# A change to a kernel

A Trainium2 kernel in raw Bass. Each change is traced through the code before it is run; then its result is given, and at the end why.

## The inputs

From the reference program:

~~~python
kernel_name = 'mk_early_fusion_d1_tok_img768_r4_1a9aac'
~~~

The reference program's inputs, by name, type and shape:

~~~text
x: float32 [2, 3, 64, 64]
txt: float32 [2, 128, 192]
L0_tok_W0: float32 [64, 48]
L0_tok_b0: float32 [64]
L0_tok_W1: float32 [64, 192]
L0_tok_b1: float32 [64]
L0_tok_W2: float32 [64, 768]
L0_tok_b2: float32 [64]
L0_tok_Wf: float32 [192, 192]
L0_tok_bf: float32 [192]
L0_tok_idx0: int32 [4096]
L0_tok_idx1: int32 [1024]
L0_tok_idx2: int32 [256]
L0_attn_w_qkv: float32 [192, 576]
L0_attn_b_qkv: float32 [576]
L0_attn_w_out: float32 [192, 192]
L0_attn_b_out: float32 [192]
L0_ffn_w_router: float32 [4, 192]
L0_ffn_gamma1: float32 [192]
L0_ffn_beta1: float32 [192]
L0_ffn_w1: float32 [1344, 192]
L0_ffn_b1: float32 [1344]
L0_ffn_w2: float32 [384, 960]
L0_ffn_b2: float32 [384]
~~~

## The kernel

This version passes the check below. Parts that the changes do not touch are left out, as marked.

~~~python
from contextlib import ExitStack
import numpy as np
import concourse.bass as bass
from concourse import mybir
F32 = mybir.dt.float32
F32R = mybir.dt.float32r
BF16 = mybir.dt.bfloat16
U32 = mybir.dt.uint32
ALU = mybir.AluOpType
ACT = mybir.ActivationFunctionType
AX_X = mybir.AxisListType.X
P = 128
B = 2
IMG = 64
CH = 3
GP = 16
EMBED = 64
D = 192
# ... lines 19 to 21 left out
SEQ = IMG_TOK + TXT_TOK
TOK = B * SEQ
NT = TOK // P
TB = SEQ // P
H = 12
HD = D // H
SLOT = 64
PAIRS = H // 2
HEADS = B * H
GROUP = 4
GROUPS = HEADS // GROUP
STEPS = HEADS // 2
AHEAD = 4
LAST = STEPS + 1
PROBS = 8
VS = 32
RING = 3
# ... lines 39 to 44 stand in the diff
CAP = SEQ // 2
ORDER = (2, 5, 0, 3, 1, 4)
BLOCKS = [0, 24, 48, 96, 192]
KC = MT + 2
SMALL = 512 + E * P + D + 1
def constants():
    def interp(n_in):
        pos = np.clip((np.arange(IMG_TOK) + 0.5) * (n_in / IMG_TOK) - 0.5, 0, n_in - 1)
        i0 = np.floor(pos).astype(int)
        i1 = np.minimum(i0 + 1, n_in - 1)
# ... lines 55 to 68 left out
    at = 512 + E * P
# ... lines 70 to 96 left out
def output_due(step):
    return (step - 3) // 2 if step % 2 == 1 and 3 <= step <= STEPS + 1 else None
def turn_order():
    order = [("in", t) for t in range(NT)] + [("A0", t) for t in range(TB)]
# ... lines 101 to 107 stand in the diff
    use_at = [{u: n for n, u in enumerate(uses[layer])} for layer in range(2)]
    turn_at = {u: n for n, u in enumerate(turn_order())}
    with ExitStack() as ctx:
        def sb(name, shape, dt=F32):
            return ctx.enter_context(nc.sbuf_tensor(name, shape, dt))
        def sem(name):
            return ctx.enter_context(nc.semaphore(name))
        psum = ctx.enter_context(nc.psum_tensor("psum", [P, 8, 512], F32))
        wide_sb = sb("wide_sb", [P, P + 512 + 16])
        small_sb = sb("small_sb", [P, SMALL])
        eye = wide_sb[:, 0:P]
        interp1 = wide_sb[:, P:P + 512]
        interp2 = small_sb[0:32, 0:512]
        eye_bf = sb("eye_bf", [P, P], BF16)
        pick_col = sb("pick_col", [P, 15], BF16)
        spread = sb("spread", [3 * E, E, P], BF16)
        masks = sb("masks", [E, D + 1], BF16)
# ... lines 125 to 136 stand in the diff
        wout_b = sb("wout_b", [D2 + 1, D])
        wr_a = sb("wr_a", [P, E])
        wr_b = sb("wr_b", [D2, E])
# ... lines 140 to 142 left out
        fc1_b = sb("fc1_b", [D2 + 1, MLP])
        fc2_sb = sb("fc2_sb", [P, KC, D])
        gelu = sb("gelu", [P, MT, TOK])
# ... lines 146 to 153 stand in the diff
        turned2 = sb("turned2", [96, 8, B, 16])
        level1 = sb("level1", [P, EMBED])
        level2 = sb("level2", [32, EMBED])
        levels = gelu[0:EMBED, 0:2, :].rearrange("p c n -> p (c n)").rearrange("p (l n) -> p l n", l=3)
        fc2_b = gelu[:, 4:MT, :].rearrange("p c n -> p (c n)").rearrange("p (c d) -> p c d", c=KC)
        hid = sb("hid", [P, NT, D])
        xn = sb("xn", [P, NT, D])
        stats = sb("stats", [P, NT, 6])
        mv = sb("mv", [P, NT, 2])
        var_eps = sb("var_eps", [P, NT])
        rstd = sb("rstd", [P, NT])
        half = sb("half", [P, NT])
        x_a = sb("x_a", [P, TOK])
        x_b = sb("x_b", [D2 + 1, TOK])
        nat_q = sb("nat_q", [P, 2, H, SLOT])
        nat_k = sb("nat_k", [P, 2, H, SLOT])
        q_t = sb("q_t", [P, PAIRS, TOK], F32R)
        k_t = sb("k_t", [P, PAIRS, TOK], F32R)
        v_sb = sb("v_sb", [P, NT, H, VS])
# ... lines 173 to 204 left out
        in_tok = sem("in_tok")
# ... lines 206 to 210 left out
        got1 = sem("got1")
        got2 = sem("got2")
        got0 = [sem(f"got0_{part}") for part in range(2)]
# ... lines 214 to 219 stand in the diff
        dve_done = sem("dve_done")
        mv_ready = sem("mv_ready")
        rstd_ready = sem("rstd_ready")
        xn_ready = sem("xn_ready")
        y_ready = sem("y_ready")
        pe_turn = sem("pe_turn")
        turned = sem("turned")
        qkv_done = sem("qkv_done")
        high_ready = sem("high_ready")
        low_ready = sem("low_ready")
        stack_psum = sem("stack_psum")
        stack_ready = sem("stack_ready")
        stack_ready_v = sem("stack_ready_v")
# ... lines 233 to 258 left out
        hin_ready = sem("hin_ready")
# ... lines 260 to 266 left out
        fc2_done = sem("fc2_done")
        z_ready = sem("z_ready")
        stored = sem("stored")
        block = ctx.enter_context(nc.Block())
        def tile_count(layer, pair, i, a):
            return (layer * STEPS + pair) * 2 * TB + 2 * i + a + 1
        @block.sync
        def _(sp):
            sp.dma_start(ix1[:], idx1).then_inc(in_idx, 16)
            sp.dma_start(ix2[:], idx2).then_inc(in_idx, 16)
            sp.dma_start(ix0[:], idx0).then_inc(in_idx, 16)
            for b in range(B):
                sp.dma_start(hid[:, TB * b + TB - 1, :], txt[b]).then_inc(in_txt, 16)
            sp.dma_start(wide_sb[:], wide).then_inc(in_wide, 16)
# ... lines 281 to 289 stand in the diff
            sp.dma_start(wr_b[:], wr[P:]).then_inc(in_out, 16)
            sp.dma_start(gb_a[:], gb[0:P]).then_inc(in_out, 16)
            sp.dma_start(gb_b[:], gb[P:]).then_inc(in_out, 16)
            sp.dma_start(fc1_a[:], fc1[0:P, 0:MLP]).then_inc(in_fc1, 16)
            sp.dma_start(fc1_b[:], fc1[P:, 0:MLP]).then_inc(in_fc1, 16)
            for half, dst in enumerate((fc2_sb, fc2_b)):
                cols = slice(half * D, (half + 1) * D)
                sp.dma_start(dst[:, 0:KC - 1, :], fc2[0:(KC - 1) * P, cols].rearrange("(c p) d -> p c d", p=P)).then_inc(in_fc2, 16)
                sp.dma_start(dst[0:D2 + 1, KC - 1, :], fc2[(KC - 1) * P:, cols]).then_inc(in_fc2, 16)
            sp.wait_ge(qkv_done, NT)
            sp.dma_start(wqkv_a[:], fc1[0:P, MLP:]).then_inc(in_qkv, 16)
            sp.dma_start(wqkv_b[:], fc1[P:, MLP:]).then_inc(in_qkv, 16)
            for layer in range(2):
                for g in range(GROUPS):
                    sp.wait_ge(rows_ready, layer * GROUPS + g + 1)
# ... lines 305 to 308 left out
            for t in range(NT):
                b, p = divmod(t, TB)
                sp.wait_ge(z_ready, t + 1)
                sp.dma_start(out[b, p * P:(p + 1) * P, :], z[:, t, :]).then_inc(stored, 16)
            sp.wait_ge(stored, 16 * NT)
        @block.gpsimd
        def _(pool):
            pool.wait_ge(in_idx, 48)
            def gather(dst, rows, index, done):
                nc.gpsimd.indirect_dma_start(
                    out=dst, out_offset=None, in_=rows,
                    in_offset=bass.IndirectOffsetOnAxis(ap=index, axis=0)).then_inc(done, 16)
            def root(n, tiles):
                pool.wait_ge(mv_ready, n + 1)
# ... lines 323 to 334 stand in the diff
                    pool.wait_ge(weight_ready, B)
                    for t in range(NT):
                        pool.wait_ge(mlp_copied, t + 1)
                        pool.tensor_tensor(mlp[:, t, :], mlp[:, t, :], weight_d[:, t, :], ALU.mult).then_inc(mlp_weighted, 1)
                        pool.wait_ge(mlp_weighted, t + 1)
                        pool.tensor_tensor(acc[:, t, :], acc[:, t, :], mlp[:, t, :], ALU.add).then_inc(mlp_added, 1)
                if layer == 0:
                    root(3, slice(0, TB))
                    root(4, slice(0, TB))
                if layer == 0:
                    root(5, slice(TB, NT))
                    root(6, slice(TB, NT))
        @block.tensor
        def _(pe):
            mm = nc.tensor.matmul
            def coarse_levels():
# ... lines 351 to 356 stand in the diff
                last.then_inc(pe_tok, 1)
                pe.wait_ge(apart, 2)
                for b in range(B):
                    last = nc.tensor.transpose(psum[0:96, 1, b * P:(b + 1) * P], own2[:, b].rearrange("p j c -> p (j c)"), eye)
                last.then_inc(pe_tok, 1)
                pe.wait_ge(ev_tok, 1)
                for jh in range(2):
                    last = mm(psum[:, 2, 0:EMBED], turned1[:, jh].rearrange("p b g -> p (b g)"), w1_sb[:, jh, :],
                              start=jh == 0, stop=jh == 1)
                last.then_inc(pe_tok, 1)
                pe.wait_ge(ev_tok, 2)
                for jh in range(8):
                    last = mm(psum[0:32, 3, 0:EMBED], turned2[:, jh].rearrange("p b g -> p (b g)"), w2_sb[:, jh, :],
                              start=jh == 0, stop=jh == 7)
                last.then_inc(pe_tok, 1)
                pe.wait_ge(ev_tok, 3)
# ... lines 373 to 448 stand in the diff
                            if f == 0:
# ... lines 450 to 458 stand in the diff
                pe.wait_ge(gelu_ready, B * MT)
                for c in range(MT):
                    last = mm(psum[:, bank, 0:D], gelu[:, c, t * P:(t + 1) * P], fc2_sb[:, c, :],
                              start=c == 0, stop=c == MT - 1)
                last.then_inc(mlp_done, 1)
            def turn_next(src, kind, t):
                n = turn_at[kind, t]
                if kind == "X":
                    pe.wait_ge(xn_ready, NT + t + 1)
                if kind == "Y":
                    pe.wait_ge(y_ready, t + 1)
                if n - 3 >= turn_at["A0", 0]:
                    pe.wait_ge(turned, n - 2)
                turn(src, t, 3 + n % 3, pe_turn)
            def logits(b):
                for t in range(b * TB, (b + 1) * TB):
                    pe.wait_ge(turned, turn_at["X", t] + 1)
                    tok = slice(t * P, (t + 1) * P)
# ... lines 477 to 509 left out
            def feed_forward_up(b, f):
                n = b * MT + f
                pe.wait_ge(hin_ready, b + 1)
                if n >= 2:
                    pe.wait_ge(gelu_ready, n - 1)
                tok = slice(b * SEQ, (b + 1) * SEQ)
# ... lines 516 to 518 left out
            def attention(layer):
                def free_ring_bank(use):
# ... lines 521 to 528 left out
                    elif before[0] == "T":
                        pe.wait_ge(turned, turn_at[f"A{layer}", before[1]] + 1)
# ... lines 531 to 535 left out
                        pe.wait_ge(rows_ready, layer * GROUPS + before[1] + 1)
                def scores_for_max(pair, qt):
                    b, p = divmod(pair, PAIRS)
# ... lines 539 to 546 stand in the diff
                def turn_maxima(g):
                    free_ring_bank(("M", g))
                    pe.wait_ge(max_ready, tile_count(layer, 2 * g + 1, TB - 1, 1))
                    for qt in range(TB):
                        last = nc.tensor.transpose(psum[0:GROUP, bank_of[layer]["M", g], qt * P:(qt + 1) * P],
                                                   neg_max[:, g % 3, qt, :], eye)
                    last.then_inc(rows_psum, 1)
                def scores_for_exp(pair, kt):
                    b, p = divmod(pair, PAIRS)
                    if pair % 2 == 0 and kt == 0:
                        pe.wait_ge(rows_in[layer][pair // 2], 16 * GROUP // 2)
# ... lines 558 to 581 left out
                def project_output(t, bank):
                    w_a, w_b, done = ((wout_a[:], wout_b[:], proj_done),
                                      (fc2_sb[:, MT, :], fc2_sb[0:D2 + 1, MT + 1, :], fc2_done))[layer]
                    tok = slice(t * P, (t + 1) * P)
                    pe.wait_ge(turned, turn_at[f"A{layer}", t] + 1)
                    mm(psum[:, bank, 0:D], att_a[:, tok], w_a, start=True, stop=False)
                    mm(psum[:, bank, 0:D], att_b[:, tok], w_b, start=False, stop=True).then_inc(done, 1)
                pe.wait_ge(stack_ready, 2 * NT * (layer + 1))
                pe.wait_ge(stack_ready_v, NT * (layer + 1))
                for step in range(-AHEAD, LAST + 1):
# ... lines 592 to 608 left out
                    if 0 <= t < TB:
                        free_ring_bank(("T", t))
                        pe.wait_ge(norm_ready, layer * GROUPS + GROUPS // B)
# ... lines 612 to 616 left out
                if layer == 0:
                    for t in range(TB):
                        turn_next(xn, "X", t)
# ... lines 620 to 624 left out
                for t in range(TB, NT):
                    if t + 1 < NT:
                        turn_next(att, f"A{layer}", t + 1)
                    if t >= TB + 2:
                        pe.wait_ge((hid_ready, z_ready)[layer], t - 1)
# ... lines 630 to 641 stand in the diff
            pe.wait_ge(hid_ready, NT)
            spread_gates(0)
            for n in range(E * TB):
                count(0, n)
            for t in range(TB, NT):
                turn_next(xn, "X", t)
            logits(1)
            pe.wait_ge(gate_all_ready, E)
            for n in range(8):
                keep_clock(0)
# ... lines 652 to 656 left out
            pe.wait_ge(turned, turn_at["Y", NT - 1] + 1)
            for f in range(MT):
# ... lines 659 to 661 left out
                if f == 1:
                    spread_gates(1)
                if f >= MT - E:
# ... lines 665 to 688 stand in the diff
                act.wait_ge(pe_turn, turn_at[kind, t] + 1)
                act.activation(dst_a[:, tok], psum[:, bank, 0:P], ACT.Copy)
                act.activation(dst_b[0:D2, tok], psum[0:D2, bank, P:2 * P], ACT.Copy).then_inc(turned, 1)
            def copy_expert_input(t):
                tok = slice(t * P, (t + 1) * P)
                n = turn_at["Y", t]
                act.wait_ge(pe_turn, n + 1)
                act.activation(x_a[:, tok], psum[:, 3 + n % 3, 0:P], ACT.Identity, scale=gb_a[:, 0:1], bias=gb_a[:, 1:2])
                act.activation(x_b[0:D2, tok], psum[0:D2, 3 + n % 3, P:2 * P], ACT.Identity,
                               scale=gb_b[:, 0:1], bias=gb_b[:, 1:2]).then_inc(turned, 1)
# ... lines 699 to 702 left out
            def copy_gate_rows(b):
                act.wait_ge(parts_psum, b + 1)
                act.activation(gate_rows[:, b * TB:(b + 1) * TB],
                               psum[0:3 * E, 7, 0:TB * P // 2].bitcast(BF16).rearrange("p (t b) -> p t b", b=P),
                               ACT.Copy).then_inc(gate_rows_ready, 1)
            def copy_gate_all(b):
                for e in range(E):
                    act.wait_ge(spread_done, b * E + e + 1)
                    act.activation(gate_all[:, b, e, :], psum[:, e % 2, 0:SEQ], ACT.Copy).then_inc(gate_all_ready, 1)
# ... lines 712 to 715 left out
            def stacks(layer, t):
                tile = ORDER[t] if layer == 0 else t
                for u in (0, 2):
                    n = 3 * (layer * NT + t) + u
                    act.wait_ge(stack_psum, n + 1)
# ... lines 721 to 749 stand in the diff
                        if 0 <= step < STEPS:
                            for a in range(2):
                                n = tile_count(layer, step, i, a) - 1
# ... lines 753 to 756 left out
                                act.activation(prob[:, head % PROBS, i, :], psum[:, 3 + n % 4, 0:SEQ], ACT.Exp,
                                               scale=float(HD) ** -0.5).then_inc(exp_ready, 1)
                        if i == 0 and maxima_due(step) is not None:
# ... lines 760 to 765 left out
                            act.activation(max_row[:, g % 2, :], psum[0:GROUP, bank_of[layer]["M", g], 0:SEQ],
                                           ACT.Copy).then_inc(rows_ready, 1)
                        if i == 0 and output_due(step) is not None:
                            g = output_due(step)
                            act.wait_ge(av_done, layer * GROUPS + g + 1)
                            act.activation(out_t[:, g % 2, :], psum[0:GROUP * VS, 7, 0:SEQ], ACT.Copy).then_inc(out_t_ready, 1)
                    if layer == 1 and 0 <= step + AHEAD < NT:
                        t = step + AHEAD
                        act.wait_ge(mlp_done, t + 1)
                        act.activation(mlp[:, t, :], psum[:, bank_of[layer]["F", t], 0:D], ACT.Copy).then_inc(mlp_copied, 1)
                    t = step - TURN_STEP
                    if 0 <= t < TB:
                        copy_turned(f"A{layer}", t, bank_of[layer]["T", t], att_a, att_b)
                if layer == 0:
                    for t in range(TB):
                        copy_turned("X", t, 3 + turn_at["X", t] % 3, xf_a, xf_b)
                    for t in range(TB):
                        copy_expert_input(t)
                    exp_logits(0)
# ... lines 785 to 796 stand in the diff
            for t in range(TB, NT):
                copy_turned("X", t, 3 + turn_at["X", t] % 3, xf_a, xf_b)
            for t in range(TB, NT):
                copy_expert_input(t)
            exp_logits(1)
            for f in range(MT):
                gelus(0, f)
                if f == 0:
# ... lines 805 to 811 stand in the diff
            chain = [0]
            def link(instruction):
                chain[0] += 1
                instruction.then_inc(dve_done, 1)
                dve.wait_ge(dve_done, chain[0])
            dve.memset(half[:], -0.5)
            def add_halves():
                dve.wait_ge(in_fc2, 64)
# ... lines 820 to 845 stand in the diff
                    dve.tensor_scalar(dst[:, t, :], src[:, t, :], mv[:, t, 0:1], rstd[:, t:t + 1],
                                      ALU.subtract, ALU.mult).then_inc(ready, 1)
            def add_residual(t, bank):
                dve.wait_ge(proj_done, t + 1)
                dve.tensor_tensor(hid[:, t, :], psum[:, bank, 0:D], hid[:, t, :], ALU.add).then_inc(hid_ready, 1)
            def second_norm(b):
                tiles = range(b * TB, (b + 1) * TB)
                normalised(3 + 2 * b, hid, xn, xn_ready, tiles)
                dve.wait_ge(xn_ready, NT + (b + 1) * TB)
                dve.tensor_tensor(acc[:, b * TB:(b + 1) * TB], hid[:, b * TB:(b + 1) * TB], xn[:, b * TB:(b + 1) * TB], ALU.add)
                moments(xn, 1e-6, tiles)
            def form_output(t, bank):
                dve.wait_ge(fc2_done, t + 1)
                link(dve.tensor_tensor(z[:, t, :], psum[:, bank, 0:D], weight_d[:, t, :], ALU.mult))
                dve.tensor_tensor(z[:, t, :], z[:, t, :], acc[:, t, :], ALU.add).then_inc(z_ready, 1)
            def middle_stack(layer, t):
                tile = ORDER[t] if layer == 0 else t
                n = 3 * (layer * NT + t) + 1
                dve.wait_ge(stack_psum, n + 1)
                for dst, pair, i in ((q_t, 4, 0), (k_t, 0, 2)):
# ... lines 866 to 880 stand in the diff
            def attention(layer):
                def normalise(g):
                    b, h0 = divmod(g * GROUP, H)
# ... lines 884 to 886 left out
                    o = psum[:, bank_of[layer]["O", g], 0:TB * P].rearrange("p (q h d) -> p q h d", q=TB, h=GROUP)
                    link(dve.reciprocal(den[:, g % 2], o[:, :, :, HD]))
                    dst = att[:, TB * b:TB * (b + 1), h0 * HD:(h0 + GROUP) * HD].rearrange("p q (h d) -> p q h d", h=GROUP)
                    dve.tensor_tensor(dst, o[:, :, :, 0:HD],
                                      den[:, g % 2].rearrange("p q (h o) -> p q h o", o=1).to_broadcast([P, TB, GROUP, HD]),
                                      ALU.mult).then_inc(norm_ready, 1)
                for step in range(-AHEAD, LAST + 1):
                    pair = step + AHEAD
                    for i in range(TB):
                        if pair < STEPS:
                            g, half_of = divmod(pair, 2)
                            for a in range(2):
                                dve.wait_ge(s1_done, tile_count(layer, pair, i, a))
# ... lines 900 to 922 left out
            dve.memset(nat_k[:], 1.0).then_inc(consts_ready, 1)
            dve.memset(v_sb[:, 0:TB], 0.0)
            normalised(0, hid, xn, xn_ready, range(2, NT, TB))
            dve.memset(v_sb[:, TB:NT], 0.0).then_inc(v_zeroed, 1)
# ... lines 927 to 929 left out
            dve.wait_ge(in_tok, 112)
# ... lines 931 to 936 left out
            dve.tensor_copy(own1[:], gat1[:].rearrange("p j (b c) -> p b j c", b=B)).then_inc(apart, 1)
            dve.wait_ge(got2, 2 * 16)
            dve.tensor_copy(own2[:], gat2[:].rearrange("p j (b c) -> p b j c", b=B)).then_inc(apart, 1)
            dve.wait_ge(pe_tok, 1)
            dve.tensor_copy(turned1[:], psum[0:96, 0, 0:B * P].rearrange("p (b j g) -> p j b g", b=B, j=2)).then_inc(ev_tok, 1)
            dve.wait_ge(pe_tok, 2)
            dve.tensor_copy(turned2[:], psum[0:96, 1, 0:B * P].rearrange("p (b j g) -> p j b g", b=B, j=8)).then_inc(ev_tok, 1)
            dve.wait_ge(pe_tok, 3)
            dve.tensor_copy(level1[:], psum[:, 2, 0:EMBED]).then_inc(ev_tok, 1)
# ... lines 946 to 954 stand in the diff
                tiles = slice(b * TB, (b + 1) * TB)
                g, total = gate[:, tiles], gsum[:, tiles]
                wide_of = lambda one: one.rearrange("p (t o) -> p t o", o=1).to_broadcast([P, TB, E])
                dve.wait_ge(logits_done, b + 1)
                logits = psum[:, 6 + b, b * TB * E:(b + 1) * TB * E].rearrange("p (t e) -> p t e", e=E)
                link(dve.tensor_reduce(top[:, tiles], logits, AX_X, ALU.max))
                dve.tensor_tensor(g, logits, wide_of(top[:, tiles]), ALU.subtract).then_inc(logits_in, 1)
                dve.wait_ge(exp4_ready, b + 1)
                link(dve.tensor_reduce(total, g, AX_X, ALU.add))
                link(dve.reciprocal(total, total))
# ... lines 965 to 969 left out
                dve.tensor_copy(part[:, tiles, 2, :], rest[:, tiles, 1, :]).then_inc(parts_ready, 1)
# ... lines 971 to 991 left out
            def expert_input(b, bank):
                tok = slice(b * SEQ, (b + 1) * SEQ)
                dve.wait_ge(turned, turn_at["Y", (b + 1) * TB - 1] + 1)
                dve.wait_ge(coef_psum, b + 1)
                dve.tensor_tensor(x_a[:, tok], x_a[:, tok], psum[:, bank, 0:SEQ], ALU.mult)
                dve.tensor_tensor(x_b[:, tok], x_b[:, tok], psum[0:D2 + 1, bank + 1, 0:SEQ], ALU.mult).then_inc(hin_ready, 1)
            def output_weights(b):
                tiles = slice(b * TB, (b + 1) * TB)
# ... lines 1000 to 1029 left out
def kernel(x, txt, L0_tok_W0, L0_tok_b0, L0_tok_W1, L0_tok_b1, L0_tok_W2, L0_tok_b2, L0_tok_Wf, L0_tok_bf,
# ... lines 1031 to 1034 left out
    a = {k: np.asarray(v) for k, v in locals().items() if k not in ("bacc", "run_bass_kernel_spmd")}
    x = a["x"]
    def patches(p):
        h = IMG // p
        t = x.reshape(B, CH, h, p, h, p).transpose(2, 4, 0, 3, 5, 1)
        return t.reshape(h * h, B * p * p * CH)
    def index(name, shape, order):
# ... lines 1042 to 1059 stand in the diff
        "wr": a["L0_ffn_w_router"].T,
        "gb": np.stack([a["L0_ffn_gamma1"], a["L0_ffn_beta1"]], axis=1),
        "fc1": bias(a["L0_ffn_w1"].T, a["L0_ffn_b1"]),
        "fc2": bias(a["L0_ffn_w2"].T, a["L0_ffn_b2"]),
        "wide": wide, "small": small,
    }
    arrays = {k: np.ascontiguousarray(v) for k, v in arrays.items()}
    nc = bacc.Bacc("TRN2", target_bir_lowering=False, num_devices=1)
    args = [nc.dram_tensor(k, v.shape, mybir.dt.from_np(v.dtype), kind="ExternalInput").ap() for k, v in arrays.items()]
    out = nc.dram_tensor("out", (B, SEQ, D), F32, kind="ExternalOutput").ap()
# ... lines 1070 to 1072 left out
~~~

## The check

Each version is built for the chip and then run in the instruction-level simulator with its race detector on. The run must end, and the outputs must be finite and agree with the reference within bounds. A version can fail by a data race, a semaphore race, a deadlock, NaN or inf, wrong values, a read of memory that it has not written, or a refusal by the build. The simulator fills memory that was never written with NaN and refuses most reads of bytes that still belong to an earlier tile.

## Change 1, to the kernel above

~~~diff
--- before.py
+++ after.py
@@ -39,6 +39,7 @@
 TURN_STEP = STEPS // 2 + 2
 LN2_STEP = STEPS
 LN3_STEP = STEPS + 1
+ROOT_FIRST = 28
 MLP = 4 * D
 MT = MLP // P
 E = 4
@@ -101,7 +102,7 @@
     order += [("X", t) for t in range(TB)] + [("Y", t) for t in range(TB)] + [("A0", t) for t in range(TB, NT)]
     order += [("X", t) for t in range(TB, NT)] + [("Y", t) for t in range(TB, NT)]
     return order + [("A1", t) for t in range(NT)]
-def early_fusion(nc, rows0, rows1, rows2, idx0, idx1, idx2, w0, w1, w2, tok_bias, wf, bf, txt,
+def early_fusion(nc, rows0, rows1, rows2, idx0, idx1, idx2, w0, w1, w2, b0, tok_bias, wf, txt,
                  wqkv, wout, wr, gb, fc1, fc2, wide, small, out):
     uses = [ring_uses(layer) for layer in range(2)]
     bank_of = [{u: n % RING for n, u in enumerate(uses[layer])} for layer in range(2)]
@@ -125,12 +126,13 @@
         ix0 = sb("ix0", [P, 32], U32)
         ix1 = sb("ix1", [P, 8], U32)
         ix2 = sb("ix2", [P, 2], U32)
-        w0_sb = sb("w0_sb", [48, EMBED])
+        w0_sb = sb("w0_sb", [EMBED, B, 96])
+        w0f = sb("w0f", [96, B, D])
+        b0_sb = sb("b0_sb", [EMBED + 1, P])
         w1_sb = sb("w1_sb", [96, 2, EMBED])
         w2_sb = sb("w2_sb", [96, 8, EMBED])
         tok_bias_sb = sb("tok_bias_sb", [EMBED, 3])
-        wf_sb = sb("wf_sb", [EMBED, 3, D])
-        bf_sb = sb("bf_sb", [P, D])
+        wf_sb = sb("wf_sb", [EMBED + 1, 3, D])
         wqkv_a = sb("wqkv_a", [P, 3 * D])
         wqkv_b = sb("wqkv_b", [D2 + 1, 3 * D])
         wout_a = sb("wout_a", [P, D])
@@ -146,8 +148,7 @@
         gat0 = sb("gat0", [P, 32, 6])
         gat1 = sb("gat1", [P, 8, 24])
         gat2 = sb("gat2", [P, 2, 96])
-        turned0 = sb("turned0", [48, B, 2, P])
-        own0 = sb("own0", [P, 2, B, GP, CH])
+        turned0 = sb("turned0", [96, 2, P])
         own1 = sb("own1", [P, B, 8, 12])
         own2 = sb("own2", [P, B, 2, 48])
         turned1 = sb("turned1", [96, 2, B, 64])
@@ -214,6 +215,12 @@
         consts_ready = sem("consts_ready")
         v_zeroed = sem("v_zeroed")
         apart = sem("apart")
+        folded = sem("folded")
+        image_turned = sem("image_turned")
+        image_done = sem("image_done")
+        image_copied = sem("image_copied")
+        v_done = sem("v_done")
+        v_copied = sem("v_copied")
         pe_tok = sem("pe_tok")
         ev_tok = sem("ev_tok")
         ev_level = sem("ev_level")
@@ -281,9 +288,8 @@
             sp.dma_start(wqkv_a[:], wqkv[0:P]).then_inc(in_qkv, 16)
             sp.dma_start(wqkv_b[:], wqkv[P:]).then_inc(in_qkv, 16)
             for dst, src in ((small_sb, small), (w1_sb, w1), (w2_sb, w2), (w0_sb, w0),
-                             (tok_bias_sb, tok_bias), (wf_sb, wf)):
+                             (tok_bias_sb, tok_bias), (wf_sb, wf), (b0_sb, b0)):
                 sp.dma_start(dst[:], src).then_inc(in_tok, 16)
-            sp.dma_start(bf_sb[:], bf[0:1, :].to_broadcast([P, D])).then_inc(in_tok, 16)
             sp.dma_start(wout_a[:], wout[0:P]).then_inc(in_out, 16)
             sp.dma_start(wout_b[:], wout[P:]).then_inc(in_out, 16)
             sp.dma_start(wr_a[:], wr[0:P]).then_inc(in_out, 16)
@@ -323,12 +329,14 @@
                 pool.tensor_tensor(rstd[:, tiles], var_eps[:, tiles], half[:, tiles], ALU.pow).then_inc(rstd_ready, 1)
             for j in range(8):
                 gather(gat1[:, j, :], rows1, ix1[:, j:j + 1], got1)
-            root(0, slice(2, NT, TB))
+                if j == 1:
+                    root(0, slice(2, NT, TB))
             for j in range(2):
                 gather(gat2[:, j, :], rows2, ix2[:, j:j + 1], got2)
             for j in range(32):
                 gather(gat0[:, j, :], rows0, ix0[:, j:j + 1], got0[j // GP])
-            root(1, slice(0, NT, TB))
+                if j == ROOT_FIRST:
+                    root(1, slice(0, NT, TB))
             root(2, slice(1, NT, TB))
             for layer in range(2):
                 if layer == 1:
@@ -351,6 +359,9 @@
                 for done, n in ((high_ready, 4), (low_ready, 2), (stack_ready, 4), (stack_ready_v, 2)):
                     pe.wait_ge(done, n)
                 pe.wait_ge(in_tok, 112)
+                for b in range(B):
+                    last = mm(psum[0:96, 6, b * D:(b + 1) * D], w0_sb[:, b, :], wf_sb[0:EMBED, 0, :], start=True, stop=True)
+                last.then_inc(folded, 1)
                 pe.wait_ge(apart, 1)
                 for b in range(B):
                     last = nc.tensor.transpose(psum[0:96, 0, b * P:(b + 1) * P], own1[:, b].rearrange("p j c -> p (j c)"), eye)
@@ -373,76 +384,99 @@
                 mm(psum[0:EMBED, 4, :], level1[:], interp1, start=True, stop=True).then_inc(pe_tok, 1)
                 pe.wait_ge(ev_tok, 4)
                 mm(psum[0:EMBED, 5, :], level2[:], interp2, start=True, stop=True).then_inc(pe_tok, 1)
-            def image_part(gt):
-                done = 2 * (gt + 1)
-                pe.wait_ge(apart, 3 + gt)
-                pe.wait_ge(stack_ready_v, done)
-                for b in range(B):
-                    last = nc.tensor.transpose(psum[0:48, 6, b * P:(b + 1) * P],
-                                               own0[:, gt, b].rearrange("p j c -> p (j c)"), eye)
-                last.then_inc(pe_tok, 1)
-                pe.wait_ge(ev_level, 3 + 2 * gt)
-                pe.wait_ge(stack_ready, 2 * done)
-                mm(psum[0:EMBED, 7, 0:B * P], w0_sb[:], turned0[:, :, gt, :], start=True, stop=True).then_inc(pe_tok, 1)
-                pe.wait_ge(ev_level, 4 + 2 * gt)
-                pe.wait_ge(high_ready, 2 * done)
-                pe.wait_ge(low_ready, done)
+                pe.wait_ge(ev_level, 2)
+            def image_base(gt):
+                if gt:
+                    pe.wait_ge(image_copied, B * gt)
+                    pe.wait_ge(xn_ready, 2 + B * gt)
+                mm(psum[:, 3, 0:B * D], b0_sb[:], wf_sb[:, 0:1, :].to_broadcast([EMBED + 1, B, D]), start=True, stop=False)
                 for b in range(B):
                     n = 2 * b + gt
-                    for lv in range(3):
-                        last = mm(psum[:, b, 0:D], levels[:, lv, n * P:(n + 1) * P], wf_sb[:, lv, :],
-                                  start=lv == 0, stop=lv == 2)
-                    last.then_inc(pe_tok, 1)
+                    at = psum[:, 3, b * D:(b + 1) * D]
+                    for lv in range(1, 3):
+                        mm(at, levels[:, lv - 1, n * P:(n + 1) * P], wf_sb[0:EMBED, lv, :], start=False, stop=False)
+            def turn_image(gt):
+                pe.wait_ge(got0[gt], GP * 16)
+                if gt:
+                    pe.wait_ge(turned, 2 + 2 * gt)
+                nc.tensor.transpose(psum[0:96, 4, 0:P], gat0[:, GP * gt:GP * (gt + 1), :].rearrange("p j c -> p (j c)"),
+                                    eye).then_inc(image_turned, 1)
+            def image_pixels(gt):
+                pe.wait_ge(ev_level, 3 + gt)
+                mm(psum[:, 3, 0:B * D], turned0[:, gt, :], w0f[:], start=False, stop=True).then_inc(image_done, 1)
             def turn(src, t, bank, done):
                 nc.tensor.transpose(psum[:, bank, 0:P], src[:, t, 0:P], eye)
                 nc.tensor.transpose(psum[0:D2, bank, P:2 * P], src[:, t, P:D], eye).then_inc(done, 1)
-            def project(layer, first, end):
-                wa, wb, at = wqkv_a, wqkv_b, 0
-                def stack_copied(n, u):
-                    if u == 1:
-                        pe.wait_ge(stack_ready_v, n + 1)
-                    else:
-                        pe.wait_ge(stack_ready, 2 * n + (u > 0) + 1)
-                def stacks(t):
-                    pe.wait_ge(high_ready, 2 * (layer * NT + t + 1))
-                    pe.wait_ge(low_ready, layer * NT + t + 1)
-                    for u in range(3):
-                        if layer * NT + t >= 1:
-                            stack_copied(layer * NT + t - 1, u)
-                        for i in range(4):
-                            c = 4 * u + i
-                            nat = (nat_q, nat_k)[c // PAIRS]
-                            pair = c % PAIRS
-                            last = nc.tensor.transpose(
-                                psum[:, 5 + u, i * P:(i + 1) * P],
-                                nat[:, t % 2, 2 * pair:2 * pair + 2, :], eye)
-                        last.then_inc(stack_psum, 1)
-                def turn_input(t):
-                    pe.wait_ge(xn_ready, t + 1)
-                    if t >= 1:
-                        pe.wait_ge(turned, t)
-                    turn(xn, ORDER[t], 4, pe_turn)
+            def stack_copied(n, u):
+                if u == 1:
+                    pe.wait_ge(stack_ready_v, n + 1)
+                else:
+                    pe.wait_ge(stack_ready, 2 * n + (u > 0) + 1)
+            def stacks(layer, t):
+                pe.wait_ge(high_ready, 2 * (layer * NT + t + 1))
+                pe.wait_ge(low_ready, layer * NT + t + 1)
+                for u in range(3):
+                    if layer * NT + t >= 1:
+                        stack_copied(layer * NT + t - 1, u)
+                    for i in range(4):
+                        c = 4 * u + i
+                        nat = (nat_q, nat_k)[c // PAIRS]
+                        pair = c % PAIRS
+                        last = nc.tensor.transpose(
+                            psum[:, 5 + u, i * P:(i + 1) * P],
+                            nat[:, t % 2, 2 * pair:2 * pair + 2, :], eye)
+                    last.then_inc(stack_psum, 1)
+            def turn_input(t):
+                pe.wait_ge(xn_ready, t + 1)
+                if t >= 1:
+                    pe.wait_ge(turned, t)
+                if t >= 4:
+                    pe.wait_ge(ev_level, 4)
+                turn(xn, ORDER[t], 4, pe_turn)
+            def project_tile(layer, t):
+                n = layer * NT + t
                 if layer == 0:
-                    turn_input(first)
-                for t in range(first, end):
-                    if layer == 0:
-                        if t + 1 < end:
-                            turn_input(t + 1)
-                        pe.wait_ge(turned, t + 1)
-                    else:
-                        pe.wait_ge(hin_ready, t // TB + 1)
-                    if t >= 2:
-                        pe.wait_ge(high_ready, 2 * (layer * NT + t - 1))
-                        pe.wait_ge(low_ready, layer * NT + t - 1)
-                    tile = ORDER[t] if layer == 0 else t
-                    tok = slice(tile * P, (tile + 1) * P)
-                    for bank, w in ((2 * (t % 2), slice(at, at + 2 * D)),
-                                    (2 * (t % 2) + 1, slice(at + 2 * D, at + 3 * D))):
-                        n = w.stop - w.start
-                        mm(psum[:, bank, 0:n], x_a[:, tok], wa[:, w], start=True, stop=False)
-                        last = mm(psum[:, bank, 0:n], x_b[:, tok], wb[:, w], start=False, stop=True)
-                    last.then_inc(qkv_done, 1)
-                    if layer == 1 and t == 1:
+                    pe.wait_ge(turned, t + 1)
+                else:
+                    pe.wait_ge(hin_ready, t // TB + 1)
+                tile = ORDER[t] if layer == 0 else t
+                tok = slice(tile * P, (tile + 1) * P)
+                if n >= 1:
+                    pe.wait_ge(v_copied, n)
+                mm(psum[:, 2, 0:D], x_a[:, tok], wqkv_a[:, 2 * D:3 * D], start=True, stop=False)
+                mm(psum[:, 2, 0:D], x_b[:, tok], wqkv_b[:, 2 * D:3 * D], start=False, stop=True).then_inc(v_done, 1)
+                if t >= 2:
+                    pe.wait_ge(high_ready, 2 * (n - 1))
+                    pe.wait_ge(low_ready, n - 1)
+                mm(psum[:, t % 2, 0:2 * D], x_a[:, tok], wqkv_a[:, 0:2 * D], start=True, stop=False)
+                mm(psum[:, t % 2, 0:2 * D], x_b[:, tok], wqkv_b[:, 0:2 * D], start=False, stop=True).then_inc(qkv_done, 1)
+            def project_text():
+                turn_input(0)
+                turn_input(1)
+                project_tile(0, 0)
+                project_tile(0, 1)
+                stacks(0, 0)
+                stacks(0, 1)
+            def project_images():
+                turn_input(2)
+                turn_input(3)
+                project_tile(0, 2)
+                project_tile(0, 3)
+                image_base(1)
+                stacks(0, 2)
+                turn_image(1)
+                stacks(0, 3)
+                image_pixels(1)
+                turn_input(4)
+                turn_input(5)
+                project_tile(0, 4)
+                project_tile(0, 5)
+                stacks(0, 4)
+                stacks(0, 5)
+            def project_experts():
+                for t in range(NT):
+                    project_tile(1, t)
+                    if t == 1:
                         coefficients(1, 6)
                         for f in range(MT):
                             feed_forward_up(1, f)
@@ -450,9 +484,9 @@
                                 turn_chosen()
                         pe.wait_ge(weight_ready, B)
                         pe.wait_ge(gelu_ready, B * MT)
-                    if t > first:
-                        stacks(t - 1)
-                stacks(end - 1)
+                    if t >= 1:
+                        stacks(1, t - 1)
+                stacks(1, NT - 1)
             def keep_clock(bank):
                 mm(psum[:, bank, 0:256], eye, wide_sb[:, 0:256], start=True, stop=True)
             def feed_forward_down(t, bank):
@@ -539,8 +573,6 @@
                     for a in range(2):
                         rows = slice(SLOT * a, SLOT * a + 3 * HD)
                         free_ring_bank(("S", pair, qt, a))
-                        if qt == a == 0:
-                            keep_clock(bank_of[layer]["S", pair, qt, a])
                         mm(psum[:, bank_of[layer]["S", pair, qt, a], 0:SEQ],
                            q_t[rows, p, b * SEQ + qt * P:b * SEQ + (qt + 1) * P],
                            k_t[rows, p, b * SEQ:(b + 1) * SEQ], start=True, stop=True).then_inc(s1_done, 1)
@@ -630,12 +662,12 @@
                     project_output(t, t % 2)
             pe.wait_ge(in_qkv, 32)
             pe.wait_ge(in_wide, 16)
-            project(0, 0, 2)
+            project_text()
             coarse_levels()
-            image_part(0)
-            project(0, 2, 4)
-            image_part(1)
-            project(0, 4, 6)
+            image_base(0)
+            turn_image(0)
+            image_pixels(0)
+            project_images()
             pe.wait_ge(in_out, 96)
             attention(0)
             gates_to_rows(0)
@@ -665,24 +697,25 @@
                     for n in range(TB):
                         count(1, TB * (f - MT + E) + n)
             pe.wait_ge(in_qkv, 64)
-            project(1, 0, NT)
+            project_experts()
             attention(1)
         @block.scalar
         def _(act):
             def coarse_levels():
-                act.wait_ge(pe_tok, 5)
+                act.wait_ge(folded, 1)
+                act.activation(w0f[:], psum[0:96, 6, 0:B * D].rearrange("p (b d) -> p b d", b=B), ACT.Copy)
                 act.wait_ge(in_tok, 112)
-                act.activation(levels[:, 1, :], psum[0:EMBED, 4, :], ACT.Identity, bias=tok_bias_sb[:, 1:2]).then_inc(ev_level, 1)
-                act.wait_ge(pe_tok, 6)
-                act.activation(levels[:, 2, :], psum[0:EMBED, 5, :], ACT.Identity, bias=tok_bias_sb[:, 2:3]).then_inc(ev_level, 1)
-            def image_part(gt):
-                act.wait_ge(pe_tok, 7 + 4 * gt)
-                act.activation(turned0[:, :, gt, :], psum[0:48, 6, 0:B * P].rearrange("p (b n) -> p b n", b=B),
-                               ACT.Copy).then_inc(ev_level, 1)
-                act.wait_ge(pe_tok, 8 + 4 * gt)
-                act.activation(levels[:, 0, :].rearrange("p (b g n) -> p b g n", b=B, g=2)[:, :, gt, :],
-                               psum[0:EMBED, 7, 0:B * P].rearrange("p (b n) -> p b n", b=B),
-                               ACT.Identity, bias=tok_bias_sb[:, 0:1]).then_inc(ev_level, 1)
+                for lv in range(1, 3):
+                    act.wait_ge(pe_tok, 4 + lv)
+                    act.activation(levels[:, lv - 1, :], psum[0:EMBED, 3 + lv, :], ACT.Identity,
+                                   bias=tok_bias_sb[:, lv:lv + 1]).then_inc(ev_level, 1)
+            def turned_image(gt):
+                act.wait_ge(image_turned, gt + 1)
+                act.activation(turned0[:, gt, :], psum[0:96, 4, 0:P], ACT.Copy).then_inc(ev_level, 1)
+            def keep_image(gt):
+                act.wait_ge(image_done, gt + 1)
+                for b in range(B):
+                    act.activation(hid[:, TB * b + gt, :], psum[:, 3, b * D:(b + 1) * D], ACT.Copy).then_inc(image_copied, 1)
             def copy_turned(kind, t, bank, dst_a, dst_b):
                 tile = ORDER[t] if kind == "in" else t
                 tok = slice(tile * P, (tile + 1) * P)
@@ -721,29 +754,52 @@
                     pair = 0 if u == 0 else 2
                     act.activation((q_t if u == 0 else k_t)[:, pair:pair + 4, tile * P:(tile + 1) * P],
                                    psum[:, 5 + u, :].rearrange("p (a b) -> p a b", b=P), ACT.Copy).then_inc(stack_ready, 1)
-            def project(layer, first, end):
-                if layer == 0:
-                    copy_turned("in", first, 4, x_a, x_b)
-                for t in range(first, end):
-                    if layer == 0 and t + 1 < end:
-                        copy_turned("in", t + 1, 4, x_a, x_b)
-                    act.wait_ge(qkv_done, layer * NT + t + 1)
-                    if t == 0:
-                        act.wait_ge(consts_ready, 1)
-                    if layer * NT + t >= 2:
-                        act.wait_ge(stack_psum, 3 * (layer * NT + t - 1))
-                    src = psum[:, 2 * (t % 2), 0:2 * D].rearrange("p (s h d) -> p s h d", s=2, h=H)
-                    for s, nat, slots in ((0, nat_q, (0, 2)), (1, nat_k, (0, 1))):
-                        dst = nat[:, t % 2].bitcast(F32R)
-                        for n, slot in enumerate(slots):
-                            last = act.activation(dst[:, :, slot * HD:(slot + 1) * HD], src[:, s], ACT.Copy)
-                        last.then_inc(high_ready, 1)
-                    if layer == 1 and t == 1:
+            def high_parts(layer, t):
+                n = layer * NT + t
+                act.wait_ge(qkv_done, n + 1)
+                if n == 0:
+                    act.wait_ge(consts_ready, 1)
+                if n >= 2:
+                    act.wait_ge(stack_psum, 3 * (n - 1))
+                src = psum[:, t % 2, 0:2 * D].rearrange("p (s h d) -> p s h d", s=2, h=H)
+                for s, nat, slots in ((0, nat_q, (0, 2)), (1, nat_k, (0, 1))):
+                    dst = nat[:, t % 2].bitcast(F32R)
+                    for slot in slots:
+                        last = act.activation(dst[:, :, slot * HD:(slot + 1) * HD], src[:, s], ACT.Copy)
+                    last.then_inc(high_ready, 1)
+            def copy_input(t):
+                copy_turned("in", t, 4, x_a, x_b)
+            def project_text():
+                copy_input(0)
+                copy_input(1)
+                high_parts(0, 0)
+                high_parts(0, 1)
+                stacks(0, 0)
+                stacks(0, 1)
+            def project_images():
+                copy_input(2)
+                copy_input(3)
+                high_parts(0, 2)
+                high_parts(0, 3)
+                stacks(0, 2)
+                turned_image(1)
+                stacks(0, 3)
+                keep_image(1)
+                copy_input(4)
+                copy_input(5)
+                high_parts(0, 4)
+                high_parts(0, 5)
+                stacks(0, 4)
+                stacks(0, 5)
+            def project_experts():
+                for t in range(NT):
+                    high_parts(1, t)
+                    if t == 1:
                         for f in range(MT):
                             gelus(1, f)
-                    if t > first:
-                        stacks(layer, t - 1)
-                stacks(layer, end - 1)
+                    if t >= 1:
+                        stacks(1, t - 1)
+                stacks(1, NT - 1)
             def attention(layer):
                 for step in range(-AHEAD, LAST + 1):
                     for i in range(TB):
@@ -785,12 +841,11 @@
                 for t in range(TB, NT):
                     kind = f"A{layer}"
                     copy_turned(kind, t, 3 + turn_at[kind, t] % 3, att_a, att_b)
-            project(0, 0, 2)
+            project_text()
             coarse_levels()
-            image_part(0)
-            project(0, 2, 4)
-            image_part(1)
-            project(0, 4, 6)
+            turned_image(0)
+            keep_image(0)
+            project_images()
             attention(0)
             copy_gate_rows(0)
             copy_gate_all(0)
@@ -805,7 +860,7 @@
                     copy_gate_rows(1)
                 if f == 1:
                     copy_gate_all(1)
-            project(1, 0, NT)
+            project_experts()
             attention(1)
         @block.vector
         def _(dve):
@@ -820,26 +875,30 @@
                 dve.tensor_tensor(fc2_sb[:, 0:KC - 1, :], fc2_sb[:, 0:KC - 1, :], fc2_b[:, 0:KC - 1, :], ALU.add)
                 link(dve.tensor_tensor(fc2_sb[0:D2 + 1, KC - 1, :], fc2_sb[0:D2 + 1, KC - 1, :],
                                        fc2_b[0:D2 + 1, KC - 1, :], ALU.add))
-            def image_part(gt):
-                dve.wait_ge(got0[gt], GP * 16)
-                dve.tensor_copy(own0[:, gt], gat0[:, GP * gt:GP * (gt + 1), :].rearrange("p j (b c) -> p b j c", b=B))\
-                   .then_inc(apart, 1)
+            def image_norm(gt):
+                tiles = range(gt, NT, TB)
+                dve.wait_ge(image_done, gt + 1)
                 for b in range(B):
-                    dve.wait_ge(pe_tok, 9 + 4 * gt + b)
-                    last = dve.tensor_tensor(hid[:, TB * b + gt, :], psum[:, b, 0:D], bf_sb[:], ALU.add)
+                    last = dve.bn_stats(stats[:, TB * b + gt, :], psum[:, 3, b * D:(b + 1) * D])
                 link(last)
-                moments(hid, 1e-5, range(gt, NT, TB))
-                normalised(1 + gt, hid, xn, xn_ready, range(gt, NT, TB))
-            def moments(src, eps, tiles):
-                for t in tiles:
-                    last = dve.bn_stats(stats[:, t, :], src[:, t, :])
-                link(last)
+                settle(1e-5, tiles)
+                dve.wait_ge(rstd_ready, gt + 2)
+                for b in range(B):
+                    t = TB * b + gt
+                    dve.tensor_scalar(xn[:, t, :], psum[:, 3, b * D:(b + 1) * D], mv[:, t, 0:1], rstd[:, t:t + 1],
+                                      ALU.subtract, ALU.mult).then_inc(xn_ready, 1)
+            def settle(eps, tiles):
                 for t in tiles:
                     last = dve.bn_aggr(mv[:, t, :], stats[:, t, :])
                 link(last)
                 span = slice(tiles[0], tiles[-1] + 1, tiles[1] - tiles[0])
                 dve.tensor_scalar(var_eps[:, span], mv[:, span, 1], eps, None,
                                   ALU.add).then_inc(mv_ready, 1)
+            def moments(src, eps, tiles):
+                for t in tiles:
+                    last = dve.bn_stats(stats[:, t, :], src[:, t, :])
+                link(last)
+                settle(eps, tiles)
             def normalised(n, src, dst, ready, tiles):
                 dve.wait_ge(rstd_ready, n + 1)
                 for t in tiles:
@@ -866,15 +925,19 @@
                     last = dve.tensor_copy(dst[:, pair:pair + 2, tile * P:(tile + 1) * P],
                                            psum[:, 6, i * P:(i + 2) * P].rearrange("p (a b) -> p a b", b=P))
                 last.then_inc(stack_ready_v, 1)
+            def low_parts(layer, t):
+                n = layer * NT + t
+                dve.wait_ge(v_done, n + 1)
+                v = psum[:, 2, 0:D].rearrange("p (h d) -> p h d", d=HD)
+                dve.tensor_copy(v_sb[:, ORDER[t] if layer == 0 else t, :, 0:HD], v).then_inc(v_copied, 1)
+                dve.wait_ge(high_ready, 2 * (n + 1))
+                bank = psum[:, t % 2, 0:2 * D].rearrange("p (s h d) -> p s h d", s=2, h=H)
+                dve.tensor_tensor(nat_q[:, t % 2, :, HD:2 * HD].bitcast(F32R), bank[:, 0], nat_q[:, t % 2, :, 0:HD], ALU.subtract)
+                dve.tensor_tensor(nat_k[:, t % 2, :, 2 * HD:3 * HD].bitcast(F32R), bank[:, 1], nat_k[:, t % 2, :, 0:HD],
+                                  ALU.subtract).then_inc(low_ready, 1)
             def project(layer, first, end):
                 for t in range(first, end):
-                    dve.wait_ge(high_ready, 2 * (layer * NT + t + 1))
-                    bank = psum[:, 2 * (t % 2), 0:2 * D].rearrange("p (s h d) -> p s h d", s=2, h=H)
-                    dve.tensor_tensor(nat_q[:, t % 2, :, HD:2 * HD].bitcast(F32R), bank[:, 0], nat_q[:, t % 2, :, 0:HD], ALU.subtract)
-                    dve.tensor_tensor(nat_k[:, t % 2, :, 2 * HD:3 * HD].bitcast(F32R), bank[:, 1], nat_k[:, t % 2, :, 0:HD], ALU.subtract)
-                    v = psum[:, 2 * (t % 2) + 1, 0:D].rearrange("p (h d) -> p h d", d=HD)
-                    last = dve.tensor_copy(v_sb[:, ORDER[t] if layer == 0 else t, :, 0:HD], v)
-                    last.then_inc(low_ready, 1)
+                    low_parts(layer, t)
                     if t > first:
                         middle_stack(layer, t - 1)
                 middle_stack(layer, end - 1)
@@ -946,9 +1009,9 @@
             dve.wait_ge(pe_tok, 4)
             dve.tensor_copy(level2[:], psum[0:32, 3, 0:EMBED]).then_inc(ev_tok, 1)
             add_halves()
-            image_part(0)
+            image_norm(0)
             project(0, 2, 4)
-            image_part(1)
+            image_norm(1)
             project(0, 4, 6)
             attention(0)
             def softmax(b):
@@ -1042,18 +1105,25 @@
         i = a[name].view(np.uint32)
         return i.reshape(shape).transpose(order)
     wide, small = constants()
+    w0 = np.zeros((EMBED, B, GP, B, CH), np.float32)
+    for b in range(B):
+        w0[:, b, :, b, :] = a["L0_tok_W0"].reshape(EMBED, GP, CH)
+    w0 = w0.reshape(EMBED, B, 96)
+    wf = np.zeros((EMBED + 1, 3, D), np.float32)
+    wf[:EMBED] = a["L0_tok_Wf"].T.reshape(3, EMBED, D).transpose(1, 0, 2)
+    wf[EMBED, 0] = a["L0_tok_bf"]
     bias = lambda w, b: np.concatenate([w, b[None, :]], axis=0)
     arrays = {
         "rows0": patches(1), "rows1": patches(2), "rows2": patches(4),
         "idx0": index("L0_tok_idx0", (2, P, GP), (1, 0, 2)).reshape(P, 32),
         "idx1": index("L0_tok_idx1", (64, 2, 8), (1, 0, 2)).reshape(P, 8),
         "idx2": index("L0_tok_idx2", (16, 8, 2), (1, 0, 2)).reshape(P, 2),
-        "w0": a["L0_tok_W0"].T,
+        "w0": w0,
         "w1": a["L0_tok_W1"].T.reshape(2, 96, EMBED).transpose(1, 0, 2),
         "w2": a["L0_tok_W2"].T.reshape(8, 96, EMBED).transpose(1, 0, 2),
+        "b0": np.concatenate([np.repeat(a["L0_tok_b0"][:, None], P, axis=1), np.ones((1, P), np.float32)]),
         "tok_bias": np.stack([a["L0_tok_b0"], a["L0_tok_b1"], a["L0_tok_b2"]], axis=1),
-        "wf": a["L0_tok_Wf"].T.reshape(3, EMBED, D).transpose(1, 0, 2),
-        "bf": a["L0_tok_bf"][None, :],
+        "wf": wf,
         "txt": a["txt"],
         "wqkv": bias(a["L0_attn_w_qkv"], a["L0_attn_b_qkv"]),
         "wout": bias(a["L0_attn_w_out"], a["L0_attn_b_out"]),
~~~

### Trace

1. The hunks in order.
 - `ROOT_FIRST = 28`, and the signature gains `b0` and loses `bf`.
 - Buffers: `w0_sb` [64,2,96], `w0f` [96,2,192], `b0_sb` [65,128], `wf_sb` [65,3,192], `turned0` [96,2,128]; `own0` and `bf_sb` go.
 - Semaphores `folded`, `image_turned`, `image_done`, `image_copied`, `v_done`, `v_copied` are added.
 - Loads: `b0` replaces the `bf` load on `in_tok`.
 - Pool: `root(0)` moves after gather j=1 of `gat1`, `root(1)` after j=28 of `gat0`.
 - PE: the fold goes to bank 6; the image sum goes to bank 3, its transposes to bank 4; Q/K go to bank `t % 2`, V to bank 2; layer 1 becomes `project_experts`; `keep_clock` leaves the score loop.
 - ACT: `turned_image`, `keep_image`, `high_parts`, and the matching order.
 - DVE: `image_norm`, `settle`, `low_parts`.
 - Host: zero-padded `w0`, extended `wf`, `b0`.

2. Arguments and loads. The `arrays` order is w0, w1, w2, b0, tok_bias, wf, txt, equal to the signature. `in_tok` receives seven loads, 7 * 16 = 112, matching `wait_ge(in_tok, 112)`. Closed.

3. Is the folded arithmetic the same? `w0[:, b, :, b, :]` is zero where the two batch indices differ, and its 96 rows run (j, b, c). Each half of `gat0` holds 16 gathers of 6 values in (b, c) order, so its transpose has the same rows. `b0_sb` carries b0 in rows 0..63 and ones in row 64, against `wf_sb[64, 0] = bf`. The sum is x·W0·Wf + b0·Wf + bf plus two levels. Values agree.

4. Bank 3. The base matmul has `start=True` over columns 0:384, and the others have `start=False`. Between base and pixels the PE writes only banks 4 to 7, so no other group clears bank 3's written-bits. For gt=1 the base waits `image_copied >= 2` and `xn_ready >= 4`. These come from ACT's two copies and from the text's 2 plus the first image pair's 2 normalisations. Closed for the overwrite.

5. Can ACT and DVE read bank 3 at once? `keep_image(gt)` and `bn_stats` both start on `image_done >= gt + 1`. The PSUM page of the Trainium skill says simultaneous reads by two engines on one bank and quadrant collide on hardware. Nothing orders these two. As a data race it is read against read, with no writer; whether the simulator reports it is not shown. It remains a possible fault.

6. Banks 4 and 6. The fold writes bank 6 after `stack_ready_v >= 2`, the last DVE read of it. ACT reads it before the activations that raise `ev_level` to 2, and PE waits for 2 before `stacks(0, 2)`. Bank 4: `turn_image(0)` follows `ev_level >= 2`; `turn_input(2)` follows pixels(0), which waited for 3; `turn_image(1)` waits `turned >= 4`; `turn_input(4)` waits `ev_level >= 4`. Closed.

7. Does Pool block itself? `root(1)` after j=28 waits `mv_ready >= 2`, from `image_norm(0)`. That needs `got0[0] = 256`, from gathers 0..15, already issued. Gathers 29..31 follow, and `root(2)` needs the second image part, whose gathers are then all issued. No cycle.

8. Layer 0 projection. Trip t=0: V in bank 2, no wait, `v_done` 1. t=1: waits `v_copied >= 1`, supplied by `low_parts(0, 0)`, which DVE reaches with `v_done >= 1`. Trips 2 and 3 need `v_copied` 2 and 3; DVE runs `project(0, 2, 4)` after `image_norm(0)`. It takes `low_parts(0, 2)` before `middle_stack(0, 2)`, so 3 arrives. The same holds for 4 and 5, ending at `v_copied` 6. Closed.

9. Layer 1, first trip. `project_tile(1, 0)`: n=6, waits `hin_ready >= 1` and `v_copied >= 6`, both met. `qkv_done` becomes 7 and `v_done` becomes 7.

10. Layer 1, t=1. `project_tile(1, 1)` has n=7 and meets `if n >= 1: pe.wait_ge(v_copied, n)`, so it needs 7. The old version issued tile 1 into banks 2 and 3 with no wait for DVE's copy of tile 0. Only after this call does the PE stream reach `coefficients(1, 6)`. The seventh `v_copied` comes only from `low_parts(1, 0)`, inside DVE's `project(1, ...)`. Has DVE reached that call by then?

11. The line calling it on DVE is left out, so both placements are tested.
 - After `expert_input(1, ...)`: that function waits `dve.wait_ge(coef_psum, b + 1)`, which is 2. The second coefficient group is the PE call `coefficients(1, 6)`, whose body is left out but whose b is 1. It sits behind the wait for `v_copied >= 7`. PE waits for DVE and DVE for PE.
 - Before `expert_input(1, ...)`: the whole body of `project` is printed. It runs low parts and `middle_stack`, and always ends in `middle_stack(layer, end - 1)`. Even for a single tile this waits on `stack_psum` for layer 1, n = 3 * 6 + 1 = 19, hence at least 20. PE raises that in `stacks(1, 0)`, after `feed_forward_up(1, f)`, which waits `hin_ready >= 2`. That is the increment of `expert_input(1)`, still later in the DVE stream. This placement would hang the old version too.
 Since the old version passes, the first placement is the one in force.

12. Can something else raise the counts? `v_copied` is a new name, so no unchanged line increments it. Six tiles of layer 0 give exactly 6. ACT cannot help: `high_parts(1, 1)` waits `qkv_done >= 8`, behind the same PE instruction. The deeper double buffering of Q/K in banks 0 and 1 does not matter, because V has one bank and its wait comes first.

13. Remaining places. `low_ready` now rides on the `nat_k` subtract, while V has its own semaphore; attention's wait on `stack_ready_v >= 12` comes from DVE instructions after every V copy. Removing `keep_clock` takes no semaphore with it.

14. Ranking. The cycle of steps 10 and 11 is met on every schedule: PE at `v_copied >= 7`, DVE at `coef_psum >= 2`. The shared read of bank 3 comes earlier but is only a possible report. The forecast is a hang at the second tile of the second layer's projection.

Verdict before the run: it deadlocks (chance of passing: 5 in 100).

### Result

The version failed with a data race.

~~~text
PsumBankConflict: PSUM bank conflict (core 0): Activation READ(psum) and the earlier DVE READ(psum) both use PSUM bank 3, partitions 0-31, and nothing orders them: the earlier instruction is DVE instruction #39 and engine Activation is only synchronized with DVE instructions through #35.
Prior Instruction I-2662 : DVE BNStats out=[dt.float32@stats_set+18:[[36, 128], [1, 6]]] in=[dt.float32@psum_set+1728:[[4096, 128], [1, 192]]]  update:S[dve_done]++1
Current Instruction I-1962 : ACT Activation wait:S[image_done]>=1 out=[dt.float32@hid_set:[[1152, 128], [1, 192]]] in=[dt.float32@psum_set+1536:[[4096, 128], [1, 192]], 0, 1, 0] func=ActivationFunctionType.Copy  update:S[image_copied]++1
~~~

## Trying a fix

Step 5 found it: I-2662 (DVE #39, offset 1728) is `bn_stats` for b=1, and I-1962 is `keep_image(0)`'s b=0 copy, both in bank 3; Activation knows DVE only through #35. `keep_image` must wait for `image_norm`. The patch also mends the cycle of steps 10 and 11.

~~~diff
--- before.py
+++ after.py
@@ -477,5 +477,5 @@
                 for t in range(NT):
                     project_tile(1, t)
-                    if t == 1:
+                    if t == 0:
                         coefficients(1, 6)
                         for f in range(MT):
@@ -715,4 +715,5 @@
             def keep_image(gt):
                 act.wait_ge(image_done, gt + 1)
+                act.wait_ge(xn_ready, 2 + B * (gt + 1))
                 for b in range(B):
                     act.activation(hid[:, TB * b + gt, :], psum[:, 3, b * D:(b + 1) * D], ACT.Copy).then_inc(image_copied, 1)
@@ -795,5 +796,5 @@
                 for t in range(NT):
                     high_parts(1, t)
-                    if t == 1:
+                    if t == 0:
                         for f in range(MT):
                             gelus(1, f)
~~~

`xn_ready` reaches 4 and 6 after DVE's last read of each bank 3 image sum, and `image_norm` never waits for `image_copied`, so the new wait closes no cycle. Coefficients and GELUs now precede the second expert tile on both PE and ACT, so DVE can pass `coef_psum` and supply the seventh `v_copied`. The main risk is a left-out line, likely around `turn_chosen`, that relies on the old order, or another conflict still hidden. Chance of passing: 82 in 100.

The patched version passed the check.

The pass confirms that both `keep_image` calls are ordered behind DVE's bank 3 reads, a cure, though it was not run on a chip. "`keep_image` must wait for `image_norm`" is too strong: DVE could wait for `image_copied` instead. Moving the expert work gives up issuing the second expert tile before it. No run tested those two hunks alone, and the cycle they address rests on step 11's inference about left-out DVE lines.

## Why change 1 failed

The deciding rule is in the PSUM page of the Trainium skill: two engines on one bank and quadrant at once collide, reads against reads included, at disjoint columns too. The later `tensor_scalar` reads were exposed in the same way. Before the change, only DVE read the projected image sum, in `image_part`.

A chip could be harmed. Both engines wait for the same `image_done` count, so their reads can overlap, and the page measures status 1004 and mostly wrong data when the reads overlap. This pair was not run on a chip.

The trace in hindsight. Step 5 found the exact pair and the skill rule, then left it as "a possible fault" because "whether the simulator reports it is not shown". The result shows that the check counts a PSUM bank conflict as a data race, and step 5 had established that nothing orders the reads.

Step 14 then ranked the layer 1 cycle first, although the unordered reads occur in layer 0, long before it.

The hang of steps 10 and 11 is likely real: tile 1 needs `v_copied` 7 while layer 0 supplies 6. It was not run, since the failure came first. The patched version puts the coefficients before tile 1 and passed, which agrees with that reading but does not prove it.

Step 13 gives `stack_ready_v >= 12` as attention's wait; that is layer 1, and layer 0 waits for 6.

To carry over. When a change lets ACT and DVE both read one PSUM bank in the same 32-partition quadrant, require an order between the two readers, even for disjoint columns with no writer. Rank such a pair by where it first occurs, ahead of a later hang.
